# A change to a kernel

A Trainium2 kernel in raw Bass. Each change is traced through the code before it is run; then its result is given, and at the end why.

## The inputs

The reference program's inputs, by name, type and shape:

~~~text
x: float32 [4, 750, 128]
L0_tok_Wl: float32 [124, 128]
L0_tok_bl: float32 [124]
L0_tok_bias: float32 [128]
L0_tok_Wc: float32 [512, 128, 31]
L0_tok_bc: float32 [512]
L0_tok_W2: float32 [128, 512]
L0_tok_b2: float32 [128]
L0_attn_W_qkv: float32 [128, 192]
L0_attn_W_out: float32 [64, 128]
L0_attn_b_out: float32 [128]
L0_ffn_Wa: float32 [3, 160, 160]
L0_ffn_ba: float32 [3, 160]
L0_ffn_Ws: float32 [3, 160, 160]
L0_ffn_bs: float32 [3, 160]
L1_attn_k: float32 [8, 128, 60, 60]
L1_attn_v: float32 [8, 128, 60, 60]
L1_attn_w_qkvs: float32 [128, 128]
L1_attn_fc_w: float32 [128, 128]
L1_attn_fc_b: float32 [128]
L1_attn_gamma: float32 [128]
L1_attn_beta: float32 [128]
L1_ffn_router_w: float32 [64, 128]
L1_ffn_bias: float32 [64]
L1_ffn_shared_w_gate: float32 [2, 64, 128]
L1_ffn_shared_w_up: float32 [2, 64, 128]
L1_ffn_shared_w_down: float32 [2, 128, 64]
L1_ffn_w_gate: float32 [64, 64, 128]
L1_ffn_w_up: float32 [64, 64, 128]
L1_ffn_w_down: float32 [64, 128, 64]
~~~

## The kernel

This version passes the check below. Parts that the changes do not touch are left out, as marked.

~~~python
from contextlib import ExitStack, contextmanager
import numpy as np
import concourse.bass as bass
from concourse import mybir
F32 = mybir.dt.float32
F16 = mybir.dt.float16
ALU = mybir.AluOpType
ACT = mybir.ActivationFunctionType
AX = mybir.AxisListType.X
B, T_IN, C = 4, 750, 128
HEADS, TAPS = 4, 31
HID = 512
MC = HID // 128
T = T_IN - TAPS + 1
P = 120
R = T // P
# ... lines 17 to 24 left out
KEYS = 7200
KW = 128
KT = KEYS // KW
TAIL = KEYS - KT * KW
CH = 4 * KW
NCH = KEYS // CH
TILES = KT + 1
CHUNKS = NCH + 1
MAXIMA = NCH * R + 1
E, FF, TOPK = 64, 64, 6
# ... lines 35 to 52 left out
DOWN, ATTN, MIX, MAX = "down", "attn", "mix", "max"
# ... lines 54 to 78 left out
    last = dict((k, at) for at, k in max_steps(B - 1))
# ... lines 80 to 82 left out
def side_steps(b):
    down = [(DOWN, b - 1, "h", k) for k in range(2)] if b else []
# ... lines 85 to 89 left out
    for row, (first, last) in ((mix, MIX_SPAN), (down + attn, ATTN_SPAN)):
# ... lines 91 to 97 left out
def shared_turns():
    turns, left, read = {}, {}, {"act_read": 0, "dve_read": 0}
    steps = [(MIX, 0, *x) for x in MIX_ALONE]
    for b in range(B + 1):
        for x in steps + [(DOWN, B - 1, "h", k) for k in range(2)] * (b == B):
            kind, at, what, k = x
            if what not in ("logits", "band", "apply", "h"):
# ... lines 105 to 122 left out
POST_STEPS = [("pe", "turn", 0, 1, 0), ("act", "turn", 0, 2, 3), ("pe", "turn", 1, 2, 3), ("act", "turn", 1, 3, 6),
# ... lines 124 to 127 left out
              ("dve", "beta", 1, 17, 36), ("dve", "add", 0, 18, 38), ("dve", "add", 1, 19, 40),
# ... lines 129 to 131 left out
              ("pe", "logits", 0, 30, 59), ("dve", "logits", 0, 32, 64), ("act", "exp", 0, 33, 67),
# ... lines 133 to 137 left out
END_STEPS = [("dve", "sum", 0, 0, 45), ("dve", "sum", 1, 0, 46), ("dve", "stats", 0, 0, 47), ("dve", "stats", 1, 0, 48),
             ("dve", "stats", 2, 0, 49), ("act", "norm", 0, 0, 51), ("act", "norm", 1, 0, 52), ("dve", "add", 0, 0, 53),
             ("dve", "add", 1, 0, 54), ("dve", "stats", 3, 0, 55), ("dve", "stats", 4, 0, 56),
# ... lines 141 to 166 left out
        last = n + 1 == B
# ... lines 168 to 174 left out
for n in range(NCH - 2):
    ITEMS += [(1, n), (0, n + 2)]
ITEMS += [(1, NCH - 2), (1, NCH - 1)] + [(b, c) for b in range(2, B) for c in ["tail"] + list(range(NCH))]
# ... lines 178 to 180 left out
class Order:
    def __init__(self, eng, sem):
        self.eng, self.sem, self.base, self.n = eng, sem, 0, 0
    def link(self, ins):
        ins.then_inc(self.sem, 1)
        self.n += 1
        self.eng.wait_ge(self.sem, self.base + self.n)
    @contextmanager
    def loop(self, first, end, per):
        before = self.base + self.n - first * per
        with self.eng.Fori(first, end) as i:
            self.base, self.n = before + i * per, 0
            yield i
            assert self.n == per, f"the body links {self.n} times, not {per}"
        self.base, self.n = before + end * per, 0
# ... lines 196 to 211 left out
def tower(nc, d, out):
    ctx = ExitStack()
    with ctx:
        def sb(name, shape, dt=F32):
            return ctx.enter_context(nc.sbuf_tensor(name, shape, dt))
# ... lines 217 to 223 left out
        ones = sb("ones", [128, 128])
        ones16 = sb("ones16", [128, 128], F16)
        causal = sb("causal", [P, P])
        before = sb("before", [P, P], F16)
        bc_sb = sb("bc_sb", [128, MC])
        tokb = sb("tokb", [128, 1])
# ... lines 230 to 236 stand in the diff
        m1 = sb("m1", [128, 128])
        zrow = sb("zrow", [1, 512], F16)
        carry = sb("carry", [P, E])
# ... lines 240 to 253 left out
        sums = sb("sums", [P, R, 2])
        den = sb("den", [P, R])
# ... lines 256 to 260 left out
        wc = [[region_k.take(MC, n, 128, dtype=F16) for _ in range(2)] for n in (EV, OD, EV)]
        ys = [[[region_k.take(XP, dtype=F16) for _ in range(2)] for _ in range(3)] for _ in range(2)]
        zz_at = region_k.at
        zz = region_k.take(MC, T)
        k_hi, k_lo, v_hi, v_lo = [], [], [], []
        for n in range(2):
# ... lines 267 to 269 left out
            v_hi.append(region_k.take(TILES, VT, dtype=F16))
            v_lo.append(region_k.take(TILES, C, dtype=F16))
# ... lines 272 to 304 left out
        p_lo = [region_c.take(T, dtype=F16) for _ in range(2)]
# ... lines 306 to 347 left out
        xnT = region_c.take(T)
        probs = region_c.take(R, E + 2)[0:P]
        rep = region_c.take(R, E + 2)[0:P]
# ... lines 351 to 353 left out
        msk = region_c.take(R, E, dtype=F16)[0:P]
        y0 = region_c.take(R, C)[0:P]
        gate2 = y0[:, :, 0:E]
        gate_t = region_c.take(T)[0:E]
# ... lines 358 to 378 left out
        gates_dram = nc.dram_tensor("gates_dram", [E, B * T], F32).ap()
        band_dram = nc.dram_tensor("band_dram", [WT, NW, HEADS * WIN], F32).ap()
        names = """mix_in const_in ones_ready warm_done gated_ready dve_own pool_own wprod_ps wprod_sb zero_ready zero_out
            x_in shifted exp_done w_ready ysum_ready y_hi_done y_ready
            shared_full act_read dve_read wc_hi_ready wc_lo_ready wc_sum wc_sum_hi wc_ready
# ... lines 384 to 390 stand in the diff
        s = {n: sem(n) for n in names}
        s_written = [sem(f"band_written{u}") for u in range(2)]
# ... lines 393 to 401 left out
        def bank(n, parts=128):
            return ps[0:parts, n]
        def two(n, parts=128):
            return ps[0:parts, n:n + 2, 0:HALF]
# ... lines 406 to 413 left out
        def product_bank(b, m, p):
            return (MC * b + m + p) % 2
# ... lines 416 to 424 left out
            return SHARED[kind, b, what, k][:2]
        mix_loads = [(wl_sb, "WlT"), (mask, "mask"), (ident, "ident"), (tokb, "tok_bias")]
# ... lines 427 to 433 stand in the diff
        CONST_IN = 16 * (len(const_loads) + len(row_loads))
        block = ctx.enter_context(nc.Block())
        @block.sync
        def _(sp):
            sp.dma_start(xt, d["xT"][0]).then_inc(s["x_in"], 16)
            for dst, name in mix_loads:
                sp.dma_start(dst[:], d[name]).then_inc(s["mix_in"], 16)
            sp.dma_start(bl_sb, d["bl"].partition_broadcast(WT)).then_inc(s["mix_in"], 16)
# ... lines 442 to 444 left out
            for b in range(B):
# ... lines 446 to 457 left out
                    if b or j >= NBAND:
                        sp.dma_start(xw[u], d["xw"][NW * b + j]).then_inc(s_band[u], 16)
# ... lines 460 to 465 stand in the diff
            def turn(b, c):
                u = TURN[b, c] % 2
# ... lines 468 to 470 left out
            def turn_tail(b):
                sp.wait_ge(s["v_split"], DONE[b, "tail"])
                sp.dma_start_transpose(v_hi[b % 2][:, KT:KT + 1, 0:C], vt_tail[:, 0]).then_inc(s_vt_tail, 16)
                sp.dma_start_transpose(v_lo[b % 2][:, KT:KT + 1, :], vt_tail[:, 1]).then_inc(s_vt_tail, 16)
            turns = list(TURN)
            def turn_of(n):
                b, c = turns[n]
                if n == 0:
                    sp.wait_ge(s["prod_full"], 3 * MC * B - 1)
# ... lines 480 to 484 left out
            for b, c in ITEMS:
                if c == "tail":
# ... lines 487 to 489 left out
                    sp.dma_start(kf_tail, d["k"][b, :, KT * KW:]).then_inc(s_tail, 16)
                    sp.dma_start(vf_tail, d["v"][b, :, KT * KW:]).then_inc(s_tail, 16)
# ... lines 492 to 496 left out
                elif n == 0:
                    sp.wait_ge(s["k16_ready"], NCH)
                else:
                    sp.wait_ge(s["first_ps"], R * NCH + 1)
# ... lines 501 to 504 left out
                if n >= 2:
                    turn_of(n - 2)
# ... lines 507 to 513 stand in the diff
                sp.dma_start(wf[n % 2], d["experts"][n]).then_inc(s_wf[n % 2], 16)
            out_t = out.rearrange("b (r p) c -> p (b r) c", p=P)
            def spread(c, n):
# ... lines 517 to 520 left out
                for k in range(2):
                    e = 2 * (n - 1) + k
                    sp.dma_start(gt[u][64 * k:64 * k + 64, :],
                                 gates_dram[e:e + 1, c * MT:(c + 1) * MT].broadcast_to((64, MT))
# ... lines 525 to 536 left out
        def _(pool):
# ... lines 538 to 547 left out
            g.memset(ones16[:], 1.0)
            g.memset(zrow[:], 0.0)
            g.memset(ones[:], 1.0).then_inc(s["ones_ready"], 1)
# ... lines 551 to 555 left out
            for n in range(2 * MC):
# ... lines 557 to 560 left out
                g.tensor_tensor(wc_s[n % 2], e, o, ALU.add).then_inc(s["wc_sum"], 1)
                if n + 2 < 2 * MC:
# ... lines 563 to 565 left out
            def power_of_variance(n):
# ... lines 567 to 569 left out
                own.link(g.tensor_tensor(vare[:], mv[:, :, 1], eps[:], ALU.add))
                own.link(g.tensor_tensor(rstd[:], vare[:], power[:], ALU.pow))
                own.link(g.tensor_tensor(nbias[:], mv[:, :, 0], rstd[:], ALU.mult))
                g.tensor_tensor(nbias[:], zero6[:], nbias[:], ALU.subtract).then_inc(s["rstd_ready"], 1)
            def ones_columns(n):
                g.memset(v_hi[n][:, :, C:C + 1], 1.0).then_inc(s["ones_columns"], 1)
            def stage_keys(c):
                src, n = (kf[0], CH) if c < NCH else (kf_tail, TAIL)
                if c < NCH:
# ... lines 579 to 585 left out
                if c + 1 < NCH:
# ... lines 587 to 591 left out
            for b in range(1, B):
                work = [(at + 0.25, "power", 3 * (b - 1) + x[3] + 1) for at, x in side_steps(b) if x[2] == "stats"]
                work += [(at + 0.1, "keys", n // R + 1) for at, n in max_steps(b) if n % R == 0 and 0 < n < R * NCH]
# ... lines 595 to 599 left out
            pool.wait_ge(s["prod_full"], 3 * MC * B - 2)
            own.link(g.memset(vt_tail, 0.0))
            def split_tail(b):
                kh, kl = k_hi[b % 2], k_lo[b % 2]
# ... lines 604 to 610 stand in the diff
                                ).then_inc(s["klo_ready"], 1)
                if b:
                    pool.wait_ge(s_vt_tail, 32 * b)
                own.link(g.tensor_copy(vt_tail[:, 0, 0:TAIL], vf_tail))
                g.tensor_tensor(vt_tail[:, 1, 0:TAIL], vf_tail, vt_tail[:, 0, 0:TAIL], ALU.subtract
                                ).then_inc(s["v_split"], 1)
            def split(b, c):
# ... lines 618 to 624 left out
                elif n == 1:
                    pool.wait_ge(s["first_ps"], R * NCH + 1)
                pool.wait_ge(s["ones_ready"], 1)
                own.link(g.tensor_copy(kh[:, at], kf[u]))
                g.tensor_tensor(kl[:, at], kf[u], kh[:, at], ALU.subtract).then_inc(s["klo_ready"], 1)
                own.link(g.tensor_copy(vt[u][:, 0], vf[u]))
                g.tensor_tensor(vt[u][:, 1], vf[u], vt[u][:, 0], ALU.subtract).then_inc(s["v_split"], 1)
            for b, c in ITEMS:
# ... lines 633 to 640 left out
                if (b, c) == (0, 0):
                    pool.wait_ge(s["prod_full"], 3 * MC * B - 1)
# ... lines 643 to 647 left out
                if b >= 2:
                    tiles = [t for e, what, k, t, _ in POST_STEPS if (e, what) == ("dve", "stats") and k % 3 == 2]
                    for n, t in enumerate(tiles):
                        if t // 4 == c:
# ... lines 652 to 658 stand in the diff
                pool.wait_ge(s_wf[n % 2], 16 * (n // 2 + 1))
                own.link(g.tensor_scalar(wf[n % 2], wf[n % 2], X_SCALE, None, ALU.mult))
                own.link(g.tensor_copy(hi[:, part], wf[n % 2]))
                g.tensor_tensor(lo[:, part], wf[n % 2], hi[:, part], ALU.subtract).then_inc(s["wf_done"], 1)
            def low_part(n, u):
                pool.wait_ge(s["a_hi_ready"], n + 1)
                g.tensor_tensor(a_lo[u], ac[u], a_hi[u], ALU.subtract).then_inc(s["a_lo_ready"], 1)
# ... lines 666 to 671 left out
        def _(act):
            a = nc.scalar
            act.wait_ge(s["ones_ready"], 1)
            a.activation(warm[:], ones[:, 0:1], ACT.Exp).then_inc(s["warm_done"], 1)
            act.wait_ge(s["zero_ready"], 1)
            for n in range(2):
                act.dma_start(band_dram.rearrange("p i (a n) -> p i a n", a=2)[:, :, n],
                              xsum[0:WT, 0:ROW // 2].unsqueeze(1).broadcast_to((WT, NW, ROW // 2))
                              ).then_inc(s["zero_out"], 16)
            def mix(b, what, k):
                if what == "logits":
# ... lines 683 to 706 left out
                elif what == "sums":
# ... lines 708 to 717 left out
            def attn(b, what, k):
# ... lines 719 to 721 left out
                elif (what, k) in PAIR_S and what != "value":
                    if what == "score":
                        act.wait_ge(s["nmax_ready"], R * b + k + 1)
                        n1 = min(k + 1, 3) * P
                        last = a.activation(pr[:, 0:n1], bank(bk, P)[:, 0:n1], ACT.Exp, bias=nm[:, k:k + 1],
                                            accum_out=sums[:, k, 0:1])
                        if k >= 3:
                            last = a.activation(pr[:, HALF:(k + 1) * P], bank(bk + 1, P)[:, 0:(k - 2) * P],
                                                ACT.Exp, bias=nm[:, k:k + 1], accum_out=sums[:, k, 1:2])
# ... lines 731 to 746 left out
            def product_done(b, m, p):
                if p:
                    act.wait_ge(s["zneg_ready"], 2 * (MC * b + m) + p)
# ... lines 750 to 768 left out
            def exponentials(b, t, u, parts=KW):
                act.wait_ge(s["st_ps"], TILES * b + t + 1)
                if not isinstance(t, int) or t > 1:
                    act.wait_ge(s["pv_done"], TILES * b + t - 1)
                elif b:
                    act.wait_ge(s["pv_done"], TILES * b)
                st = two(2 * u, parts)
                a.activation(halves(p_hi[u][0:parts]), st, ACT.Exp).then_inc(s["p_hi_ready"], 1)
                a.activation(st, st, ACT.Exp).then_inc(s["exp_sum"], 1)
            def step(kind, b, what, k):
                {SOLO: solo, END: end, POST: post}[kind](b, what, k)
            def solo(b, what, k):
# ... lines 781 to 785 left out
                if what == "score":
                    act.wait_ge(s["nmax_ready"], R * b + k + 1)
                    if k < 4:
                        last = a.activation(pr_l[:, 0:n1], bank(5, P)[:, 0:n1], ACT.Exp, bias=nm[:, k:k + 1],
                                            accum_out=sums[:, k, 0:1])
# ... lines 791 to 814 left out
            def end(b, what, k):
# ... lines 816 to 821 left out
                if what == "x":
                    a.activation(xnT[:, half], bank(5)[:, 0:HALF], ACT.Copy).then_inc(s["post_free"], 1)
                else:
                    a.activation(q_hi[:, b, half], bank(5)[:, 0:HALF], ACT.Copy).then_inc(s["q_hi_done"], 1)
            def post(b, what, k):
# ... lines 827 to 831 left out
                elif what == "turn":
                    act.wait_ge(s["post_full"], USE[POST, b, what, k])
                    a.activation(xnT[:, half], bank(bk)[:, 0:HALF], ACT.Copy).then_inc(s["post_free"], 1)
# ... lines 835 to 838 left out
                elif what == "exp":
                    act.wait_ge(s["shifted_logits"], b + 1)
                    a.activation(probs[:, :, 0:E], probs[:, :, 0:E], ACT.Exp).then_inc(s["logits_exp"], 1)
                elif what == "gates":
# ... lines 843 to 845 left out
                    a.activation(gate_t[:, half], bank(bk, E)[:, 0:HALF], ACT.Copy).then_inc(s["gate_turned"], 1)
# ... lines 847 to 850 left out
            for b in range(B):
# ... lines 852 to 865 left out
                act.wait_ge(s["rden_ready"], b + 1)
# ... lines 867 to 869 left out
                last.then_inc(s["acc_free"], 1)
# ... lines 871 to 896 left out
        def _(dve):
# ... lines 898 to 900 left out
            def mix(b, what, k):
                if what == "logits":
# ... lines 903 to 913 left out
                    v.tensor_tensor(taps[k], taps[k], wmx.unsqueeze(2).broadcast_to((WT, GW * HEADS, TAPS)),
                                    ALU.subtract).then_inc(s["shifted"], 1)
# ... lines 916 to 948 left out
                elif what == "sums":
                    dve.wait_ge(s["wc_sum_hi"], k + 1)
                    at = slice(8 * (k % 2), 8 * (k % 2) + 8)
                    v.scalar_tensor_tensor(
# ... lines 953 to 955 left out
                        op0=ALU.mult, op1=ALU.subtract).then_inc(s["wc_ready"], 1)
            def selu(b, m, odd, z):
                n = 2 * (MC * b + m) + odd
                bias = bc_sb[:, m:m + 1]
                v.tensor_scalar(zn, z, bias, 0.0, ALU.add, ALU.min).then_inc(s["zneg_ready"], 1)
# ... lines 961 to 967 left out
            def product_done(b, m, p):
                bk = product_bank(b, m, p)
                dve.wait_ge(s["prod_full"], 3 * (MC * b + m) + p + 1)
                if p == 0:
                    own.link(v.tensor_scalar(even_sb, bank(bk)[:, 0:HALF + 1], 1 / W_SCALE, None, ALU.mult))
                    dve.sem_inc(s["prod_free"], 1)
                elif p == 1:
# ... lines 975 to 978 left out
                    dve.sem_inc(s["prod_free"], 1)
                    selu(b, m, 0, z_even)
                else:
                    own.link(v.scalar_tensor_tensor(out=z_odd, in0=bank(bk)[:, 0:HALF], scalar=1 / W_SCALE,
                                                    in1=z_odd, op0=ALU.mult, op1=ALU.add))
                    dve.sem_inc(s["prod_free"], 1)
                    selu(b, m, 1, z_odd)
            def down(b, k):
                turn, bk = shared(b, "h", k, DOWN)
                dve.wait_ge(s["shared_full"], turn)
                own.link(v.tensor_tensor(h[:, b * R + 3 * k:b * R + 3 * k + 3, :],
                                         bank(bk, P)[:, 0:3 * C].rearrange("p (r c) -> p r c", c=C),
                                         rows[:, 0:1, :].broadcast_to((P, 3, C)), ALU.add))
                dve.sem_inc(s["dve_read"], 1)
# ... lines 993 to 1007 left out
            def attn(b, what, k):
# ... lines 1009 to 1038 left out
                elif (what, k) == ("stats", 2):
                    dve.wait_ge(s["norm_done"], 3 * b + 2)
                    own.link(v.tensor_tensor(x, x, xn, ALU.add))
                    statistics(x, 3 * b + 3)
                elif (what, k) == ("query", 1):
                    dve.wait_ge(s["q_hi_done"], b + 1)
                    own.link(v.tensor_tensor(halves(q_lo[:, b, :]), two(bk + 2), halves(q_hi[:, b, :]), ALU.subtract))
                    dve.sem_inc(s["t_free"], 1)
                    dve.sem_inc(s["q_done"], 1)
            def shifts(b):
                if b:
                    dve.wait_ge(s["mx_free"], 1 + MAXIMA * b)
                own.link(v.tensor_reduce(nm[:], mxk if b else mx0[:], AX, ALU.max, negate=True))
# ... lines 1052 to 1055 left out
            def first_maximum(n):
                dve.wait_ge(s["first_ps"], n + 1)
                if n == R * NCH:
                    v.tensor_reduce(mx0[:, :, 0], bank(3, P)[:, 0:R * TAIL].rearrange("p (r k) -> p r k", r=R), AX, ALU.max
                                    ).then_inc(s["first_free"], 1)
                    dve.wait_ge(s["first_free"], n + 1)
                    return
                dst = mx0[:, n % R, n // R + 1:n // R + 2]
                v.tensor_reduce(dst, bank(max_slot(n), P), AX, ALU.max).then_inc(s["first_free"], 1)
            for what, k in MIX_ALONE:
                mix(0, what, k)
            for b in range(B):
                if b == 0:
                    dve.wait_ge(s["const_in"], CONST_IN)
                for m, p, quarter, early, steps in layer_order(b):
# ... lines 1071 to 1076 left out
                    for kind, at, what, k in steps:
# ... lines 1078 to 1081 left out
                        if kind == DOWN:
                            down(at, k)
                        if what == "shift":
                            shifts(0)
            for k in range(2):
                down(B - 1, k)
            def low_part(b, t, u, parts=KW):
                dve.wait_ge(s["exp_sum"], TILES * b + t + 1)
                v.tensor_tensor(halves(p_lo[u][0:parts]), two(2 * u, parts), halves(p_hi[u][0:parts]),
                                ALU.subtract).then_inc(s["lo_ready"], 1)
            def maximum_of(b, c, r):
                dve.wait_ge(s["mx_ps"], MAXIMA * (b - 1) + 1 + R * c + r + 1)
                v.tensor_reduce(mxk[:, r, c + 1:c + 2], bank(4, P), AX, ALU.max).then_inc(s["mx_free"], 1)
# ... lines 1095 to 1099 left out
            def prepare_tail(b):
                dve.wait_ge(s["mx_ps"], MAXIMA * (b - 1) + 1)
                v.tensor_reduce(mxk[:, :, 0], bank(4, P)[:, 0:R * TAIL].rearrange("p (r k) -> p r k", r=R),
                                AX, ALU.max).then_inc(s["mx_free"], 1)
            def step(kind, b, what, k):
                {SOLO: solo, END: end, POST: post}[kind](b, what, k)
            def solo(b, what, k):
# ... lines 1107 to 1109 left out
                elif what == "score":
# ... lines 1111 to 1113 left out
                    own.link(v.tensor_tensor(diag, diag, causal[:], ALU.add))
                    last = v.tensor_reduce(mx2[:, 0:1], bank(5, P)[:, 0:n1], AX, ALU.max)
                    if k >= 4:
                        dve.wait_ge(s["post_free"], USE[SOLO, b, "early", k])
                        last = v.tensor_reduce(mx2[:, 1:2], pr_l[:, 0:HALF], AX, ALU.max)
                    own.link(last)
                    own.link(v.tensor_reduce(nm[:, k:k + 1], mx2[:, 0:1 + k // 4], AX, ALU.max, negate=True))
                    dve.sem_inc(s["nmax_ready"], 1)
                else:
                    dve.wait_ge(s["post_full"], USE[SOLO, b, what, k])
                    own.link(v.tensor_reduce(den[:, k:k + 1], sums[:, k, 0:1 + k // 4], AX, ALU.add))
                    own.link(v.reciprocal(rden[:, k:k + 1], den[:, k:k + 1]))
                    own.link(v.scalar_tensor_tensor(out=x[:, k, :], in0=bank(5, P)[:, 0:C], scalar=rden[:, k:k + 1],
                                                    in1=x[:, k, :], op0=ALU.mult, op1=ALU.add))
                    dve.sem_inc(s["post_free"], 1)
            def end(b, what, k):
                x, y = h[:, b * R:(b + 1) * R, :], xres[:, b * R:(b + 1) * R, :]
                xh, yh = (z[:, 3 * (k % 2):3 * (k % 2) + 3, :] for z in (x, y))
                if what == "sum":
                    own.link(v.tensor_tensor(xh, xh, rows[:, 1:2, :].broadcast_to((P, 3, C)), ALU.add))
                elif what == "stats":
                    statistics(x, 3 * b + 2 + k // 3, (k % 3,))
                elif what == "add":
                    dve.wait_ge(s["norm_done"], 3 * b + 2)
                    own.link(v.tensor_tensor(xh, xh, yh, ALU.add))
                else:
                    half = slice(k * HALF, (k + 1) * HALF)
                    dve.wait_ge(s["q_hi_done"], b + k + 1)
                    own.link(v.tensor_tensor(q_lo[:, b, half], bank(5)[:, 0:HALF], q_hi[:, b, half], ALU.subtract))
                    dve.sem_inc(s["post_free"], 1)
                    dve.sem_inc(s["q_done"], 1)
            def post(b, what, k):
# ... lines 1146 to 1148 left out
                if what == "fc":
                    dve.wait_ge(s["post_full"], USE[POST, b, what, k])
                    part = x[:, 3 * k:3 * k + 3, :]
                    own.link(v.tensor_tensor(part, part, bank(bk, P)[:, 0:3 * C].rearrange("p (r c) -> p r c", c=C),
                                             ALU.add))
                    dve.sem_inc(s["post_free"], 1)
                elif what == "sum":
                    own.link(v.tensor_tensor(xh, xh, rows[:, 2:3, :].broadcast_to((P, 3, C)), ALU.add))
                elif what == "stats":
                    statistics(x if k < 3 else y, 3 * B + 2 * b + k // 3 + 1, (k % 3,))
                elif what in ("gamma", "beta"):
                    dve.wait_ge(s["norm_done"], 3 * B + 2 * b + 1)
                    n = 3 if what == "gamma" else 4
                    own.link(v.tensor_tensor(xh, xh, rows[:, n:n + 1, :].broadcast_to((P, 3, C)),
                                             ALU.mult if what == "gamma" else ALU.add))
                elif what == "add":
                    own.link(v.tensor_tensor(yh, yh, xh, ALU.add))
                elif what == "low":
                    half = slice(k * HALF, (k + 1) * HALF)
                    dve.wait_ge(s["post_free"], USE[POST, b, "x", k])
                    own.link(v.tensor_tensor(q_lo[:, b, half], xnT[:, half], q_hi[:, b, half], ALU.subtract))
# ... lines 1170 to 1179 stand in the diff
                elif what == "exp":
                    dve.wait_ge(s["logits_exp"], b + 1)
                    own.link(v.tensor_reduce(den[:], probs[:, :, 0:E], AX, ALU.add))
                    own.link(v.reciprocal(rden[:], den[:]))
                    own.link(v.tensor_tensor(probs[:, :, 0:E], probs[:, :, 0:E],
                                             rden[:].unsqueeze(2).broadcast_to((P, R, E)), ALU.mult))
                elif what == "top":
                    v.memset(idle[:], 0.0)
                    for r in range(3 * k, 3 * k + 3):
                        last = v.max(top8[:, r, :], probs[:, r, 0:E])
# ... lines 1190 to 1192 left out
                elif what == "choose":
                    v.memset(idle[:], 0.0)
                    for r in range(3 * k, 3 * k + 3):
                        last = v.match_replace(rep[:, r, :], top6[:, r, :], probs[:, r, :], -2.0)
                    own.link(last)
                    if k:
                        own.link(v.tensor_scalar(msk, rep[:, :, 0:E], -1.5, None, ALU.is_lt))
                        dve.sem_inc(s["msk_ready"], 1)
                elif what == "share":
                    own.link(v.tensor_reduce(den[:], top8[:, :, 0:TOPK], AX, ALU.add))
                    own.link(v.tensor_scalar(den[:], den[:], 1e-9, None, ALU.add))
                    own.link(v.reciprocal(rden[:], den[:]))
                    own.link(v.tensor_tensor(probs[:, :, 0:E], probs[:, :, 0:E], msk, ALU.mult))
                    own.link(v.tensor_tensor(probs[:, :, 0:E], probs[:, :, 0:E],
                                             rden[:].unsqueeze(2).broadcast_to((P, R, E)), ALU.mult))
                elif what == "place":
                    dve.wait_ge(s["post_full"], USE[POST, b, what, k])
                    own.link(v.tensor_tensor(slot[:, :, 0:E], bank(bk, P)[:, 0:R * E].rearrange("p (r e) -> p r e", e=E),
                                             carry[:].unsqueeze(1).broadcast_to((P, R, E)), ALU.add))
                    v.tensor_scalar(slot[:, :, 0:E], slot[:, :, 0:E], float(CAP), X_SCALE, ALU.is_lt, ALU.mult)
                    own.link(v.tensor_tensor(carry[:], carry[:], bank(bk, P)[:, R * E:R * E + E], ALU.add))
                    dve.sem_inc(s["post_free"], 1)
                elif (what, k) == ("gates", 0):
                    own.link(v.tensor_tensor(gate2, slot[:, :, 0:E], probs[:, :, 0:E], ALU.mult))
                    dve.sem_inc(s["gates_ready"], 1)
            for b in range(B):
                if b + 1 < B:
                    prepare_tail(b + 1)
                def eight(i):
                    for t in range(8):
# ... lines 1223 to 1225 left out
                        if isinstance(i, int):
# ... lines 1227 to 1232 left out
                low_part(b, KT, 0, TAIL)
                if b + 1 < B:
# ... lines 1235 to 1241 stand in the diff
                dve.sem_inc(s["rden_ready"], 1)
                for r in range(3):
                    o = r * (C + 1)
                    last = v.tensor_scalar(y0[:, r, :], ps[0:P, 6, o:o + C], rden[:, r:r + 1], None, ALU.mult)
                last.then_inc(s["acc_free"], 1)
# ... lines 1247 to 1266 left out
            def chunk_done(c):
                dve.wait_ge(s["out_ps"], c + 1)
                dve.wait_ge(s["fin_out"], 16 * (c + 1))
                own.link(v.tensor_tensor(fin, bank(turn_bank(c), P).rearrange("p (r c) -> p r c", c=C),
                                         h[:, c * (MT // P):(c + 1) * (MT // P), :], ALU.add))
# ... lines 1272 to 1284 left out
        def _(pe):
            mm = nc.tensor.matmul
            def mix(b, what, k):
# ... lines 1288 to 1290 left out
                if what == "logits":
# ... lines 1292 to 1299 left out
                if what == "logits":
# ... lines 1301 to 1313 left out
            def down(b, k):
                pe.wait_ge(s["z_ready"], 2 * MC * (b + 1))
                _, bk, left, _ = SHARED[DOWN, b, "h", k]
                pe.wait_ge(s[left[0]], left[1])
                for r in range(3):
                    t = (3 * k + r) * P
                    for m in range(MC):
                        last = mm(bank(bk, P)[:, r * C:(r + 1) * C], zz[:, m, t:t + P], w2_sb[:, m, :],
                                  start=(m == 0), stop=(m == MC - 1))
                last.then_inc(s["shared_full"], 1)
# ... lines 1324 to 1368 left out
            def first_maximum(n):
# ... lines 1370 to 1373 left out
                if left is not None:
                    pe.wait_ge(s["first_free"], left + 1)
# ... lines 1376 to 1378 left out
                if n == R * NCH:
# ... lines 1380 to 1385 left out
            def conv(b, m, p, quarter, early):
                n = (EV, OD, EV)[p]
                if quarter == 0:
                    turn = 3 * (MC * b + m) + p
                    if turn >= 2:
                        pe.wait_ge(s["prod_free"], turn - 1)
# ... lines 1392 to 1416 left out
            def weight_products():
                pe.wait_ge(s["const_in"], CONST_IN)
# ... lines 1419 to 1422 left out
            for b in range(B):
                for m, p, quarter, early, steps in layer_order(b):
# ... lines 1425 to 1427 left out
                    if b == 0 and (m, p, quarter) == (MC - 1, 2, 3):
                        pe.wait_ge(s["wprod_sb"], 1)
                    for kind, at, what, k in steps:
# ... lines 1431 to 1434 left out
                        if kind == DOWN:
                            down(at, k)
# ... lines 1437 to 1468 left out
            def end(b, what, k):
# ... lines 1470 to 1478 left out
                else:
                    last = mm(bank(5)[:, 0:HALF], g1[:], xnT[:, half], start=True, stop=True)
                last.then_inc(s["post_full"], 1)
            def post(b, what, k):
# ... lines 1483 to 1486 left out
                if what == "turn":
                    pe.wait_ge(s["acc_free"], 2 * (b + 1))
# ... lines 1489 to 1491 left out
                elif what == "fc":
                    for r in range(3):
                        last = mm(bank(bk, P)[:, r * C:(r + 1) * C], xnT[:, (3 * k + r) * P:(3 * k + r + 1) * P], m1[:],
# ... lines 1495 to 1498 left out
                        last = nc.tensor.transpose(bank(bk)[:, r * P:(r + 1) * P], xres[:, b * R + 3 * k + r, :],
                                                   ident[0:P, 0:P])
# ... lines 1501 to 1508 stand in the diff
                        o = bank(bk, P)[:, r * E:(r + 1) * E]
                        for t in range(min(r + 1, R)):
                            w = before if t == r else ones16[0:P, 0:P]
                            last = mm(o, w[:] if t == r else w, msk[:, t, :], start=(t == 0),
                                      stop=(t == min(r, R - 1)))
                elif what == "gates":
                    pe.wait_ge(s["gates_ready"], b + 1)
                    for r in range(3):
                        last = nc.tensor.transpose(bank(bk, E)[:, r * P:(r + 1) * P], gate2[:, 3 * k + r, :],
# ... lines 1518 to 1525 left out
            def prepare_tail(b):
                pe.wait_ge(s["klo_ready"], 2 + DONE[b, "tail"])
                pe.wait_ge(s["mx_free"], MAXIMA * (b - 1) + 1)
                for r in range(R):
                    last = mm(bank(4, P)[:, r * TAIL:(r + 1) * TAIL], q_hi[:, b, r * P:(r + 1) * P],
                              k_hi[b % 2][:, KT * KW:], start=True, stop=True)
                last.then_inc(s["mx_ps"], 1)
            def key_scores(b, t, u, parts=KW, row=None):
                first = isinstance(t, int) and t < 2
                if b or not first:
                    pe.wait_ge(s["lo_ready"], TILES * b + (0 if first else t - 1))
                if b == 0 and t % 4 == 0:
                    pe.wait_ge(s["klo_ready"], 2 + DONE[b, t // 4 if t < KT else "tail"])
                at = slice(t * KW, t * KW + parts)
                kh, kl = k_hi[b % 2][:, at], k_lo[b % 2][:, at]
                for w in range(2):
                    q = slice(w * HALF, (w + 1) * HALF)
                    mm(bank(2 * u + w, parts)[:, 0:HALF], kh, q_hi[:, b, q], start=True, stop=False)
                    mm(bank(2 * u + w, parts)[:, 0:HALF], kh, q_lo[:, b, q], start=False, stop=False)
                if row is not None:
                    maximum_of(b + 1, *row)
# ... lines 1547 to 1553 stand in the diff
                    last = mm(bank(2 * u + w, parts)[:, 0:HALF], ones16[0:P, 0:parts],
                              sh[:, w * HALF:(w + 1) * HALF], start=False, stop=True)
                last.then_inc(s["st_ps"], 1)
            def weigh(b, t, u, parts=KW, row=None):
                at = slice(t, t + 1) if isinstance(t, int) else bass.ds(t, 1)
                vh = v_hi[b % 2][0:parts, at, 0:C + 1].rearrange("p a c -> p (a c)")
                vl = v_lo[b % 2][0:parts, at, :].rearrange("p a c -> p (a c)")
                def sums(r, n=C + 1):
                    o = (r % 3) * (C + 1)
                    return ps[0:P, 6 + r // 3, o:o + n]
                if b == 0 and t == KT:
                    pe.wait_ge(s_vt_tail, 32)
                elif b == 0 and t % 4 == 0:
                    n = TURN[b, t // 4]
                    pe.wait_ge(s_vt[n % 2], 32 * (n // 2 + 1))
# ... lines 1569 to 1590 stand in the diff
            for b in range(B):
                if b:
                    pe.wait_ge(s["klo_ready"], 2 + DONE[b, NCH - 1])
                    for n in (TURN[b, NCH - 2], TURN[b, NCH - 1]):
                        pe.wait_ge(s_vt[n % 2], 32 * (n // 2 + 1))
                    pe.wait_ge(s_vt_tail, 32 * (b + 1))
                    pe.wait_ge(s["ones_columns"], 2)
# ... lines 1598 to 1611 stand in the diff
                if b + 1 < B:
                    prepare_tail(b + 1)
                def eight(i, last):
                    for t in range(8):
# ... lines 1616 to 1618 left out
                        if last and t == 7:
                            key_scores(b, KT, 0, TAIL)
# ... lines 1621 to 1625 left out
                        if isinstance(i, int):
                            for x in beside(b, "pe", 8 * i + t):
                                step(*x)
# ... lines 1629 to 1635 stand in the diff
                xh, xl = x_hi[:, at], x_lo[:, at]
                pe.wait_ge(s["up_free"], n + 1)
                for k, (wh, wl) in enumerate(((wg_hi, wg_lo), (wu_hi, wu_lo))):
# ... lines 1639 to 1645 left out
            def down(n):
                sq, u, c = n % NSEQ, n % SETS, n // NSEQ
                pe.wait_ge(s["a_lo_ready"], n + 1)
                o = bank(sum_bank(c))[:, 0:MT]
                mm(o, wd_hi[:, bass.ds(sq * C, C)], a_hi[u], start=(sq == 0), stop=False)
                mm(o, wd_hi[:, bass.ds(sq * C, C)], a_lo[u], start=False, stop=False)
                mm(o, wd_lo[:, bass.ds(sq * C, C)], a_hi[u], start=False, stop=(sq == PAIRS)
                   ).then_inc(s["down_done"], 1)
# ... lines 1654 to 1659 left out
            pe.wait_ge(s["wf_done"], 3 * NWP)
# ... lines 1661 to 1665 left out
            for n in range(ALLP):
# ... lines 1667 to 1677 left out
                if n == 0:
                    pe.wait_ge(s["acc_free"], 2 * B)
                down(n)
# ... lines 1681 to 1686 left out
def _pieces(w):
    w = w.reshape(MC, 128, C, TAPS).transpose(0, 2, 3, 1)
    out = np.zeros((2 * MC, C, WPIECE // 128, 128), w.dtype)
    for n in range(2 * MC):
# ... lines 1691 to 1693 left out
    return out.reshape(2 * MC, C, WPIECE)
def _laid_out(i):
# ... lines 1696 to 1700 left out
    d = {
# ... lines 1702 to 1704 left out
        "bl": f(i["L0_tok_bl"]).reshape(-1),
        "tok_bias": f(i["L0_tok_bias"]).reshape(-1, 1),
        "WcT": _pieces(np.asarray(i["L0_tok_Wc"])),
        "bc": f(np.asarray(i["L0_tok_bc"]).reshape(MC, 128).T),
        "W2T": f(np.asarray(i["L0_tok_W2"]).T.reshape(MC, 128, C).transpose(1, 0, 2)),
# ... lines 1710 to 1712 left out
        "k": f(i["L1_attn_k"]).reshape(B, C, KEYS),
        "v": f(i["L1_attn_v"]).reshape(B, C, KEYS),
        "W1": f(i["L1_attn_w_qkvs"]),
        "fcT": f(np.asarray(i["L1_attn_fc_w"]).T),
        "fcb": f(i["L1_attn_fc_b"]),
# ... lines 1718 to 1724 stand in the diff
        d[name] = f(qkv[:, 64 * n:64 * (n + 1)].T)
    def pieces(w):
        return w.reshape(128, NWP, NSEQ * 128 // NWP).transpose(1, 0, 2)
    def projection(shared, experts):
        return pieces(np.concatenate([np.asarray(shared), np.asarray(experts)]).reshape(NSEQ * 128, C).T)
    down = np.concatenate([np.asarray(i["L1_ffn_shared_w_down"]), np.asarray(i["L1_ffn_w_down"])])
    d["experts"] = f(np.concatenate([
        projection(i["L1_ffn_shared_w_gate"], i["L1_ffn_w_gate"]),
        projection(i["L1_ffn_shared_w_up"], i["L1_ffn_w_up"]),
        pieces(down.reshape(NSEQ, 2, C, FF).transpose(1, 3, 0, 2).reshape(128, NSEQ * C))]))
# ... lines 1735 to 1741 left out
    d["before"] = np.triu(np.ones((P, P), np.float16), 1)
    r, c = np.arange(128)[:, None] % E, np.arange(PAIRS * 128)[None, :]
# ... lines 1744 to 1756 left out
~~~

## The check

Each version is built for the chip and then run in the instruction-level simulator with its race detector on. The run must end, and the outputs must be finite and agree with the reference within bounds. A version can fail by a data race, a semaphore race, a deadlock, NaN or inf, wrong values, a read of memory that it has not written, or a refusal by the build. The simulator fills memory that was never written with NaN and refuses most reads of bytes that still belong to an earlier tile.

## Change 1, to the kernel above

~~~diff
--- before.py
+++ after.py
@@ -230,7 +230,7 @@
         w2_sb = sb("w2_sb", [128, MC, C])
         rows = sb("rows", [P, 6, C])
         rw_sb = sb("rw_sb", [128, E])
-        rb_sb = sb("rb_sb", [1, E])
+        rb_sb = sb("rb_sb", [P, E])
         g0 = sb("g0", [128, 128])
         m0 = sb("m0", [128, 128])
         g1 = sb("g1", [128, 128])
@@ -384,7 +384,7 @@
             prod_full prod_free zneg_ready zexp_done z_ready ones_columns
             s_full s_free t_full t_free nmax_ready norm_done var_ready rstd_ready q_hi_done q_done
             post_full post_free k16_in k16_ready first_ps first_free klo_ready v_split mx_ps mx_free shift_ready
-            st_ps p_hi_ready exp_sum lo_ready pv_done acc_ps acc_free rden_ready wf_done
+            st_ps p_hi_ready exp_sum lo_ready pv_done acc_free rden_ready wf_done
             shifted_logits logits_exp msk_ready gates_ready gate_turned gates_out
             gate_ps up_ps up_free silu_done a_ready a_hi_ready a_lo_ready down_done
             out_cm_ready out_ps fin_ready fin_out""".split()
@@ -427,7 +427,7 @@
         const_loads = [
             (wq_sb, "WqT"), (wk_sb, "WkT"), (wv_sb, "WvT"), (wo_sb, "Wo"),
             (w1_sb, "W1"), (fc_sb, "fcT"), (bc_sb, "bc"), (w2_sb, "W2T"), (causal, "causal"),
-            (before, "before"), (rw_sb, "rwT"), (rb_sb, "rb"),
+            (before, "before"), (rw_sb, "rwT"),
         ]
         row_loads = ["b2", "bo", "fcb", "gamma", "beta"]
         MIX_IN = 16 * (len(mix_loads) + 1)
@@ -460,6 +460,7 @@
                 if b == 0:
                     for dst, name in const_loads:
                         sp.dma_start(dst[:], d[name]).then_inc(s["const_in"], 16)
+                    sp.dma_start(rb_sb[:], d["rb"].partition_broadcast(P)).then_inc(s["const_in"], 16)
                     for n, name in enumerate(row_loads):
                         sp.dma_start(rows[:, n, :], d[name].partition_broadcast(P)).then_inc(s["const_in"], 16)
             sp.wait_ge(s["y_ready"], 3 * B)
@@ -507,7 +508,7 @@
             for n in range(len(turns) - 2, len(turns)):
                 turn_of(n)
             sp.wait_ge(s["klo_ready"], 2 + CHUNKS * B)
-            sp.wait_ge(s["acc_ps"], B - 1)
+            sp.wait_ge(s["pv_done"], TILES * (B - 1))
             for n in range(3 * NWP):
                 if n >= 2:
                     sp.wait_ge(s["wf_done"], n - 1)
@@ -604,7 +605,7 @@
                 if b == 1:
                     pool.wait_ge(s["prod_full"], 3 * MC * B)
                 if b >= 2:
-                    pool.wait_ge(s["acc_ps"], b - 1)
+                    pool.wait_ge(s["pv_done"], TILES * (b - 1))
                 pool.wait_ge(s_tail, 32 * (b + 1))
                 own.link(g.tensor_copy(kh[:, KT * KW:], kf_tail))
                 g.tensor_tensor(kl[:, KT * KW:], kf_tail, kh[:, KT * KW:], ALU.subtract
@@ -652,7 +653,7 @@
                             power_of_variance(3 * B + 2 * (b - 2) + n + 1)
             for n in range(2):
                 power_of_variance(3 * B + 2 * (B - 2) + n + 1)
-            pool.wait_ge(s["acc_ps"], B - 1)
+            pool.wait_ge(s["pv_done"], TILES * (B - 1))
             for n in range(3 * NWP):
                 part = slice((n % NWP) * (NSEQ * 128 // NWP), (n % NWP + 1) * (NSEQ * 128 // NWP))
                 hi, lo = ((wg_hi, wg_lo), (wu_hi, wu_lo), (wd_hi, wd_lo))[n // NWP]
@@ -1170,10 +1171,12 @@
                 elif what == "logits":
                     dve.wait_ge(s["post_full"], USE[POST, b, what, k])
                     logits = bank(bk, P)[:, 0:R * E].rearrange("p (r e) -> p r e", e=E)
-                    own.link(v.tensor_reduce(den[:], logits, AX, ALU.max))
-                    own.link(v.tensor_tensor(probs[:, :, 0:E], logits, den[:].unsqueeze(2).broadcast_to((P, R, E)),
-                                             ALU.subtract))
+                    own.link(v.tensor_tensor(probs[:, :, 0:E], logits, rb_sb[:].unsqueeze(1).broadcast_to((P, R, E)),
+                                             ALU.add))
                     dve.sem_inc(s["post_free"], 1)
+                    own.link(v.tensor_reduce(den[:], probs[:, :, 0:E], AX, ALU.max))
+                    own.link(v.tensor_tensor(probs[:, :, 0:E], probs[:, :, 0:E],
+                                             den[:].unsqueeze(2).broadcast_to((P, R, E)), ALU.subtract))
                     dve.sem_inc(s["shifted_logits"], 1)
                     v.memset(probs[:, :, E:E + 2], -1.0)
                     v.memset(top6, -1.0)
@@ -1235,7 +1238,7 @@
                     shifts(b + 1)
                 for x in beside(b, "dve", KT):
                     step(*x)
-                dve.wait_ge(s["acc_ps"], b + 1)
+                dve.wait_ge(s["pv_done"], TILES * (b + 1))
                 for n in range(2):
                     last = v.reciprocal(rden[:, 3 * n:3 * n + 3], ps[0:P, 6 + n, C:3 * (C + 1):C + 1])
                 own.link(last)
@@ -1501,8 +1504,7 @@
                 elif what == "logits":
                     for r in range(R):
                         o = bank(bk, P)[:, r * E:(r + 1) * E]
-                        mm(o, xnT[:, r * P:(r + 1) * P], rw_sb[:], start=True, stop=False)
-                        last = mm(o, ones[0:1, 0:P], rb_sb[:], start=False, stop=True)
+                        last = mm(o, xnT[:, r * P:(r + 1) * P], rw_sb[:], start=True, stop=True)
                 elif what == "place":
                     pe.wait_ge(s["msk_ready"], b + 1)
                     for r in range(R + 1):
@@ -1547,7 +1549,11 @@
                 for w in range(2):
                     q = slice(w * HALF, (w + 1) * HALF)
                     mm(bank(2 * u + w, parts)[:, 0:HALF], kl, q_hi[:, b, q], start=False, stop=False)
-                if isinstance(t, int) and t == 0:
+                if b == t == 0:
+                    pe.wait_ge(s["first_free"], R * NCH + 1)
+                    pe.wait_ge(s["prod_free"], 3 * MC * B)
+                    down(B - 1, 0)
+                if t == 0:
                     pe.wait_ge(s["shift_ready"], b + 1)
                 sh = (shift[b % 2] if b else shift0[:]).rearrange("p r q -> p (r q)")
                 for w in range(2):
@@ -1569,22 +1575,19 @@
                 if b == 0 and t == 0:
                     pe.wait_ge(s["ones_columns"], 1)
                 pe.wait_ge(s["p_hi_ready"], TILES * b + t + 1)
+                if b and t == 0:
+                    pe.wait_ge(s["acc_free"], 2 * b)
                 for r in range(R):
                     ph = p_hi[u][0:parts, r * P:(r + 1) * P]
-                    mm(sums(r), ph, vh, start=False, stop=False, skip_group_check=True)
+                    mm(sums(r), ph, vh, start=t == 0 and r % 3 == 0, stop=False, skip_group_check=True)
                     mm(sums(r, C), ph, vl, start=False, stop=False, skip_group_check=True)
                 if row is not None:
                     maximum_of(b + 1, *row)
                 pe.wait_ge(s["lo_ready"], TILES * b + t + 1)
                 for r in range(R):
-                    last = mm(sums(r), p_lo[u][0:parts, r * P:(r + 1) * P], vh, start=False, stop=False,
+                    last = mm(sums(r), p_lo[u][0:parts, r * P:(r + 1) * P], vh, start=False, stop=t == KT,
                               skip_group_check=True)
                 last.then_inc(s["pv_done"], 1)
-            def zero_sums(start):
-                for w in range(2):
-                    last = mm(bank(6 + w, P)[:, 0:3 * (C + 1)], ones16[0:1, 0:P], zrow[:, 0:3 * (C + 1)],
-                              start=start, stop=not start, skip_group_check=True)
-                return last
             pe.wait_ge(s["s_free"], NS * (B - 1))
             pe.wait_ge(s["t_free"], NT * (B - 1))
             pe.wait_ge(s["q_done"], B - 1)
@@ -1598,14 +1601,8 @@
                 else:
                     pe.wait_ge(s["prod_free"], 3 * MC * B)
                 key_scores(b, 0, 0)
-                if b:
-                    pe.wait_ge(s["acc_free"], 2 * b)
-                zero_sums(True)
                 if b == 0:
-                    pe.wait_ge(s["first_free"], R * NCH + 1)
-                    for k in range(2):
-                        down(B - 1, k)
-                    pe.wait_ge(s["prod_free"], 3 * MC * B)
+                    down(B - 1, 1)
                     pe.wait_ge(s["dve_read"], SHARED[DOWN, B - 1, "h", 1][3])
                 if b + 2 == B:
                     pe.wait_ge(s["q_done"], B + 1)
@@ -1629,7 +1626,6 @@
                 for i in range(EIGHTS):
                     eight(i, i == LAST)
                 weigh(b, KT, 0, TAIL)
-                zero_sums(False).then_inc(s["acc_ps"], 1)
             def up(n):
                 c, sq, u = n // NSEQ, n % NSEQ, n % SETS
                 at = bass.ds(c * MT, MT)
@@ -1718,7 +1714,7 @@
         "gamma": f(i["L1_attn_gamma"]),
         "beta": f(i["L1_attn_beta"]),
         "rwT": f(np.asarray(i["L1_ffn_router_w"]).T),
-        "rb": f(i["L1_ffn_bias"]).reshape(1, -1),
+        "rb": f(i["L1_ffn_bias"]),
     }
     qkv = np.asarray(i["L0_attn_W_qkv"])
     for n, name in enumerate(("WqT", "WkT", "WvT")):
~~~

### Trace

1. The hunks, in order.
 - `rb_sb` goes from `[1, E]` to `[P, E]`.
 - The semaphore name `acc_ps` is removed.
 - `(rb_sb, "rb")` leaves `const_loads`.
 - SP gains one broadcast DMA into `rb_sb`, incrementing `const_in` by 16.
 - SP and Pool waits on `acc_ps` become waits on `pv_done` at multiples of `TILES` (four places).
 - DVE `logits` adds `rb_sb`, releases the bank, then reduces and subtracts in `probs`.
 - The DVE evacuation waits on `pv_done`.
 - PE `logits` loses its bias matmul.
 - `key_scores` runs `down(B - 1, 0)` before the shift part, when `b == t == 0`.
 - `weigh` takes the `acc_free` wait and start/stop flags on banks 6 and 7. `zero_sums` and its calls go.
 - `rb` on the host loses its reshape.

2. `rb_sb` space. A `[1, E]` fp32 tensor already reserves 256 bytes on every partition, so `[P, E]` takes the same. The DMA source `d["rb"].partition_broadcast(P)` has the form used for `gamma` and `fcb`, whose host arrays also come from `f(...)` unreshaped. The shape closes as long as the bias is one-dimensional, as its old reshape to `(1, -1)` suggests.

3. Does `const_in` still count its loads? The constant is `CONST_IN = 16 * (len(const_loads) + len(row_loads))`, unchanged.
 - Before: `const_loads` holds 4 (`wq` to `wo`), 5 (`w1`, `fc`, `bc`, `w2`, `causal`) and 3 (`before`, `rw`, `rb`), so 12. `row_loads` has 5. CONST_IN = 16 * 17 = 272, and 17 DMAs increment by 16 each, giving 272.
 - After: `const_loads` has 11, so CONST_IN = 16 * 16 = 256. SP issues 11 from the loop, 1 for `rb_sb` and 5 rows: 17 DMAs, total 272.
 The added DMA is outside both lists but increments the same semaphore. The waits `pe.wait_ge(s["const_in"], CONST_IN)` and `dve.wait_ge(s["const_in"], CONST_IN)` stop 16 short.

4. Does issue order save it, with only the last DMA (`beta`) left uncovered? The Trainium skill's DMA page states that completion is not FIFO per issuing engine, that engines finish independently, and that DMAs in flight sharing a semaphore can fill each other's counts. No SP wait is printed between the 17 issues: they stand directly in `if b == 0:`. So 256 can be met by any 16 of 17, or by partial counts from all. For example, `w1_sb` may be short of some increments while `beta` has all 16. The PE goes straight from this wait into `weight_products`, and DVE goes on to use `bc_sb` in `selu` and `rows[:, 0:1]` in `down`. No other printed wait on `const_in` asks for 272. The value that releases the wait comes from an undetermined set of increments.

5. `pv_done` replacing `acc_ps`. `weigh` increments once per tile: t = 0..55 and KT = 56, so TILES = 57 per batch. Totals are 57, 114, 171, 228. Old `acc_ps >= b + 1` maps to 57(b+1). Pool at b = 2 waits 57 where it waited 1; SP and Pool at the end wait 171 where they waited 3. Only the PE increments, and its matmuls complete in program order per the Trainium skill's TensorE page, so the last matmul's increment covers banks 6 and 7. This closes.

6. Flags on banks 6 and 7. At t = 0, r = 0 starts in bank 6 and r = 3 in bank 7. The Trainium skill's PSUM page says a start clears bits of the whole 2 KiB bank over the written quadrants. P = 120 touches all four quadrants. r = 1, 2 (offsets 129, 258) and r = 4, 5 then find clear bits and overwrite; the C-column `vl` matmul accumulates. At t = 1 and t = 56 no start occurs and everything accumulates. The printed loop is `for i in range(EIGHTS)`, so t is a Python int and `t == 0` is a real comparison.

7. `acc_free`. For b = 1, `weigh(1, 0)` waits 2 before its first write to banks 6/7. ACT and DVE each add one after reading the sums of batch 0, before their own work on batch 1's tile 0. Nothing between the old and new wait places writes banks 6/7 in the printed lines, and `turn` has its own `acc_free` wait. No cycle is visible.

8. `down(B - 1, 0)` inside `key_scores(0, 0, 0)`. Could its start clear the open score groups in banks 0 and 1? The passing order ran this `down` while ACT still had banks 0/1 to read, so its bank must be another. It waits `first_free` and `prod_free` first. DVE runs `shifts(0)` inside its layer loop, before its `down(B - 1, k)`, so the later shift wait is met. `down(B - 1, 1)` still precedes the `dve_read` wait. No deadlock follows.

9. Router bias. The `logits` matmul is now a full group with start and stop. DVE reads one PSUM input and one SBUF input, both fp32, P partitions. Each result is linked by `own.link`, and `post_free` is raised after the only PSUM read. The arithmetic equals the old one. The `rb_sb` bytes are read long after, though their ordering also rests on the short `const_in` wait.

10. Weighing. Accumulator flags, `pv_done` counts, the moved `down` and the bias arithmetic hold. The `const_in` total of 272 against a wait of 256 exists on every schedule and is met early, at the first constant wait. The unordered reads of constants are its consequence; the earliest fault is the wait itself, which different DMA increments can meet. A semaphore race is forecast, with a data race on a constant buffer as the alternative report.

Verdict before the run: it fails with a semaphore race (chance of passing: 4 in 100).

### Result

The version failed with a semaphore race.

~~~text
SemaphoreRace: DVE (I-5498) waits for semaphore $101 const_in >= 256, which can be met by SP (I-78) (incremented it to 16), SP (I-79) (incremented it to 32), SP (I-80) (incremented it to 48), SP (I-81) (incremented it to 64), SP (I-82) (incremented it to 80), SP (I-83) (incremented it to 96), SP (I-84) (incremented it to 112), SP (I-85) (incremented it to 128), SP (I-86) (incremented it to 144), SP (I-87) (incremented it to 160), SP (I-88) (incremented it to 176), SP (I-89) (incremented it to 192), SP (I-90) (incremented it to 208), SP (I-91) (incremented it to 224), SP (I-92) (incremented it to 240), SP (I-93) (incremented it to 256) and also by SP (I-79) (incremented it to 32), SP (I-80) (incremented it to 48), SP (I-81) (incremented it to 64), SP (I-82) (incremented it to 80), SP (I-83) (incremented it to 96), SP (I-84) (incremented it to 112), SP (I-85) (incremented it to 128), SP (I
~~~

## Trying a fix

Step 3 found this fault. The message's `const_in >= 256` is its `CONST_IN` = 16 * (11 + 5), and I-78 to I-93 are sixteen of its seventeen loads; the second set begins at I-79, and the message is cut within it. The total has to count the `rb_sb` load: 272.

~~~diff
--- before.py
+++ after.py
@@ -432,5 +432,5 @@
         row_loads = ["b2", "bo", "fcb", "gamma", "beta"]
         MIX_IN = 16 * (len(mix_loads) + 1)
-        CONST_IN = 16 * (len(const_loads) + len(row_loads))
+        CONST_IN = 16 * (len(const_loads) + 1 + len(row_loads))
         block = ctx.enter_context(nc.Block())
         @block.sync
~~~

With 11 + 1 + 5 loads the wait becomes 272, which only all seventeen DMAs together can reach, so the increments that meet it are determined and both the PE and DVE waits cover `rb_sb`. `MIX_IN` already counts its broadcast load with the same + 1. No space or deadlock risk is added. What remains is a second fault hidden so far, in the moved `down`, in the accumulator flags or in the `pv_done` waits. Chance of passing: 77 in 100.

The patched version passed the check.

The run confirms that 272 closes the race and that no fault hidden behind it shows in the simulator; the patched version was not run on a chip. It does not test any of the change's other hunks alone. The patch cures the fault: both printed waits on `CONST_IN`, on the PE and on DVE, take the full total from the one line. It gives up no part of the change, and the printed code shows no other place to mend.

## Why change 1 failed

The rule is the one that step 4 cites: completion is not FIFO per issuing engine, and DMAs in flight that share a semaphore can fill each other's counts. So, over loads in flight together, a wait vouches for a given load only at their full total. Before the change the wait was that total: the lists held 12 + 5 entries, one for each DMA.

A chip would be exposed too: a constant could be read before it landed. No run shows stale data.

The trace in hindsight. The forecast was right, and by the right cause. Step 3 decided it with 272 against 256, and step 4 supplied the missing order between completions. One count in step 1 is false: the SP and Pool waits on `acc_ps` that become `pv_done` waits are three (one on SP, two on Pool), and the fourth is the DVE wait listed separately. The forecast does not rest on that count. The patched version changes only `CONST_IN` and passes, which settles for the simulator the doubts of steps 5 to 9: `pv_done` counts, start flags in banks 6 and 7, the `acc_free` wait, the moved `down` and the router bias. Steps 7 and 8 rested partly on left-out lines, and step 8 inferred the bank of `down` from the old order instead of reading it. Step 2 took the one-dimensional bias from its old reshape.

To carry over. When a DMA moves out of a list whose length sets a semaphore's wait value, recount every increment of that semaphore against the constant; a wait short of the total over DMAs in flight together does not say which of them landed.
